# A change to a kernel

A Trainium2 kernel in raw Bass. Each change is traced through the code before it is run; then its result is given, and at the end why.

## The inputs

From the reference program:

~~~python
kernel_name = 'mk_macaron_d4_jaxref_r8_6fdff7'
~~~

The reference program's inputs, by name, type and shape:

~~~text
L0_attn_inputs: float32 [16, 256, 128]
L0_attn_key_param_tokens: float32 [512, 128]
L0_attn_value_param_tokens: float32 [512, 128]
L0_ffn_router_w: float32 [8, 128]
L0_ffn_w1: float32 [8, 256, 128]
L0_ffn_b1: float32 [8, 256]
L0_ffn_w2: float32 [8, 128, 256]
L0_ffn_b2: float32 [8, 128]
L1_attn_Wq: float32 [128, 128]
L1_attn_bq: float32 [128]
L1_attn_Wk: float32 [128, 128]
L1_attn_bk: float32 [128]
L1_attn_Wv: float32 [128, 128]
L1_attn_bv: float32 [128]
L1_attn_Wo: float32 [128, 128]
L1_attn_bo: float32 [128]
L1_ffn_Wr: float32 [128, 2]
L1_ffn_br: float32 [2]
L1_ffn_Wg: float32 [128, 8]
L1_ffn_bg: float32 [8]
L1_ffn_W1: float32 [8, 128, 512]
L1_ffn_b1: float32 [8, 512]
L1_ffn_W2: float32 [8, 512, 128]
L1_ffn_b2: float32 [8, 128]
L1_ffn_D1: float32 [128, 512]
L1_ffn_d1b: float32 [512]
L1_ffn_D2: float32 [512, 128]
L1_ffn_d2b: float32 [128]
L2_attn_Wq: float32 [128, 128]
L2_attn_Wk: float32 [128, 128]
L2_attn_Wv: float32 [128, 128]
L2_attn_Wo: float32 [128, 128]
L2_ffn_router_weight: float32 [16, 128]
L2_ffn_router_bias: float32 [16]
L2_ffn_w_gate: float32 [16, 64, 128]
L2_ffn_w_up: float32 [16, 64, 128]
L2_ffn_w_down: float32 [16, 128, 64]
L3_attn_Wq: float32 [128, 128]
L3_attn_Wk: float32 [128, 128]
L3_attn_Wv: float32 [128, 128]
L3_ffn_W1: float32 [512, 128]
L3_ffn_b1: float32 [512]
L3_ffn_W2: float32 [128, 512]
L3_ffn_b2: float32 [128]
~~~

## The kernel

This version passes the check below. Parts that the changes do not touch are left out, as marked.

~~~python
from contextlib import ExitStack
import numpy as np
import concourse.bass as bass
from concourse import mybir
F32 = mybir.dt.float32
F32R = mybir.dt.float32r
U32 = mybir.dt.uint32
BF16 = mybir.dt.bfloat16
ALU = mybir.AluOpType
ACT = mybir.ActivationFunctionType
AX = mybir.AxisListType
P = 128
D = 128
B, T = 16, 256
TOK = B * T
CH = 512
NT = CH // P
NC = TOK // CH
SEQ = CH // T
LN_EPS = 1e-5
NEG = -1e9
LOWEST = -3.0e38
HEADS = 16
HD = D // HEADS
GAMMA = 0.96875
FF0 = dict(kind="ffn", name="ff0", n=16, ne=8, act=ACT.Gelu, route="softmax", coef=0.5)
PAT = dict(kind="pattention", name="pat", n=4, ne=1, act=ACT.Gelu, route=None, coef=1.0)
FF1 = dict(kind="ffn", name="ff1", n=36, ne=9, act=ACT.Relu, route="softmax_dense", coef=0.5)
AT1 = dict(kind="attention", name="at1", n=0, ne=0, act=None, route=None, coef=1.0, heads=16, per=2)
GLU = dict(kind="glu", name="glu", n=8, ne=8, act=ACT.Silu, route="grouped", coef=0.5)
AT2 = dict(kind="attention", name="at2", n=0, ne=0, act=None, route=None, coef=1.0, heads=1, per=1)
FF3 = dict(kind="ffn", name="ff3", n=4, ne=1, act=ACT.Gelu, route=None, coef=0.5)
RET = dict(kind="retention", name="ret", n=0, ne=0, act=None, route=None, coef=1.0)
LAYERS = [FF0, PAT, FF0, FF1, AT1, FF1, GLU, AT2, GLU, FF3, RET, FF3]
def columns(parts):
    at, out = 0, {}
    for name, width in parts:
        out[name] = (at, width)
        at += width
    return out, at
W0_COLS, W0_N = columns([(f"{w}{e}", 256) for e in range(8) for w in ("w1_", "w2_")])
WS_COLS, WS_N = columns([("router0", D), ("router1", D), ("key", 512), ("value", 512),
                         ("wq1", D), ("wk1", D), ("wv1", D), ("wo1", D)])
WB_COLS, WB_N = columns([("w1", 36 * D), ("w2", 36 * D)])
WA_COLS, WA_N = columns([("gate", 8 * D), ("up", 8 * D), ("down", 8 * D), ("router2", D), ("sel2", 8 * D),
# ... lines 46 to 48 left out
B_PIECE = WB_N // (3 * NC)
A_PIECE = WA_N // NC
assert B_PIECE * 3 * NC == WB_N and A_PIECE * NC == WA_N
C_COLS, C_N = columns([("ident", P), ("iota", 16), ("bias2", 16), ("b1_0", 16), ("b2_0", 8),
                       ("b1_1", 36), ("b2_1", 9), ("b1_3", 4), ("b2_3", 1), ("rb0", 1), ("rb1", 1), ("rb2", 1),
                       ("bq", 1), ("bk", 1), ("bo", 1), ("bv", D), ("hmask", HEADS), ("cmask", P)])
HOOKS = ["stats", "z", "zT", "zsplit", "fin", "logits", "logitsT", "back", "r1", "rx", "r2a", "r2b", "r2c", "r2d", "cs", "cT"]
PE_AT = {"zT": 2, "logits": 5, "fin": 5, "back": 7}
TILE_AT = {"stats": 0, "z": 2, "zsplit": 5, "logitsT": 8, "fin": 8, "r1": 9, "rx": 11,
           "r2a": 11, "r2b": 12, "r2c": 14, "r2d": 14}
LAST_AT = {FF0["n"]: {"cs": 13, "cT": 15}, FF1["n"]: {"cs": 14, "cT": 17}}
DENSE_PE_AT = {"zT": 1, "fin": 2}
DENSE_TILE_AT = {"stats": 0, "z": 1, "zsplit": 3, "fin": 3}
GAIN_LAG, SCALE_LAG = 2, 2
R_STEPS = {"softmax": 13, "softmax_dense": 14, "grouped": 23}
TERNARY_STEPS = 14
R_BEFORE_EXP = {"softmax": 3, "softmax_dense": 3, "grouped": 1}
R_WIDTH = {"softmax": 8, "softmax_dense": 10, "grouped": 16}
FIRST = [("ws", 0, 256)] + [("w0", i * 512, 512) for i in range(8)] + [("ws", 256 + i * 512, 512) for i in range(3)]
START = ["stats", "z", "zsplit", 0, "logitsT", 1, 2, "r1", 3, 4, "rx", "r2a", 5, "r2b", 6, "r2c", 7, "r2d", 8, "cT", 9, 10, 11]
assert [i for i in START if isinstance(i, int)] == list(range(len(FIRST)))
GLU_AT = {"stats": 0, "z": 1, "zT": 1, "zsplit": 2, "logits": 2, "fin": 3, "logitsT": 3, "back": 3, "r1": 4, "rx": 4,
          "r2a": 4, "r2b": 5, "r2c": 5, "r2d": 6, "cs": 6, "cT": 6}
assert all(k < GLU["n"] - 1 for k in GLU_AT.values())
def twelve_sublayers(nc, x_in, w0, ws, wb, wa, w3, cst, sel, x_out, layers=LAYERS):
    NL = len(layers)
    with ExitStack() as ctx:
        def sb(name, shape, dt=F32):
            return ctx.enter_context(nc.sbuf_tensor(name, shape, dt))
        def sem(name):
            return ctx.enter_context(nc.semaphore(name))
        x = sb("x", [P, TOK])
        z_hi, z_lo = sb("z_hi", [P, 2, CH], F32R), sb("z_lo", [P, 2, CH], F32R)
        ws_hi, ws_lo = sb("ws_hi", [P, WS_N], F32R), sb("ws_lo", [P, WS_N], F32R)
        with nc.sbuf_tensor("values2", [P, NT, D], F32) as values2, nc.sbuf_tensor("turned_p2", [P, 2, 6 * P], F32) as turned_p2, \
                nc.sbuf_tensor("queries", [P, TOK], F32) as queries, nc.sbuf_tensor("moments", [P, 2, T], F32) as moments, \
                nc.sbuf_tensor("decay", [P, T], F32) as decay, nc.sbuf_tensor("states", [P, T], F32) as states, \
                nc.sbuf_tensor("states_t", [P, T], F32) as states_t, nc.sbuf_tensor("ternary", [P, 4, 512], F32) as ternary, \
                nc.sbuf_tensor("w3_hi", [P, W3_N], F32R) as w3_hi, nc.sbuf_tensor("w3_lo", [P, W3_N], F32R) as w3_lo:
            pass
        wb_hi, wb_lo = sb("wb_hi", [P, WB_N], F32R), sb("wb_lo", [P, WB_N], F32R)
        with nc.sbuf_tensor("w0_hi", [P, W0_N], F32R) as w0_hi, nc.sbuf_tensor("w0_lo", [P, W0_N], F32R) as w0_lo:
            pass
        with nc.sbuf_tensor("values1", [P, NT, HEADS * (D + HD)], F32) as values1, nc.sbuf_tensor("turned_p1", [P, 2, 6 * P], F32) as turned_p1:
# ... lines 93 to 95 left out
        stage = sb("stage", [P, 2, A_PIECE])
# ... lines 97 to 103 left out
        stats = sb("stats", [P, NT, 6])
# ... lines 105 to 126 left out
        cT = sb("cT", [32, 2, CH], F32R)
# ... lines 128 to 136 left out
        w_size = sb("w_size", [P, 8])
        def const(name, rows=P, lo=0, hi=None):
            a, w = C_COLS[name]
            return consts[0:rows, a + lo:a + (w if hi is None else hi)]
        ident = const("ident")
        bank = [ctx.enter_context(nc.psum_tensor(f"bank{i}", [P, CH], F32)) for i in range(8)]
# ... lines 143 to 148 left out
        first_piece_in = [sem("first_piece_in0"), sem("first_piece_in1")]
        first_piece_hi, first_piece_split = sem("first_piece_hi"), sem("first_piece_split")
# ... lines 151 to 180 left out
        def wait(eng, s, value):
            if isinstance(value, int) and value <= 0:
                return
            eng.wait_ge(s, value)
        def before(L, f):
            return sum(f(layers[i]) for i in range(L)) * NC
        TILES = [before(L, lambda y: y["n"] if y["kind"] in ("ffn",) else 0) for L in range(NL + 1)]
        ROUTED = [before(L, lambda y: 1 if y["route"] else 0) for L in range(NL + 1)]
        EXPERTS = [before(L, lambda y: y["ne"] if y["kind"] in ("ffn",) else 0) for L in range(NL + 1)]
        GAINS = [before(L, lambda y: y["ne"] if y["route"] else 0) for L in range(NL + 1)]
        ADDS = [before(L, lambda y: y["ne"] - 1 if y["kind"] == "ffn" and y["route"] else 0) for L in range(NL + 1)]
        PAIRS = [before(L, lambda y: y["n"] if y["kind"] == "glu" else 0) for L in range(NL + 1)]
        GLUS = [before(L, lambda y: 1 if y["kind"] == "glu" else 0) for L in range(NL + 1)]
        PATS = [before(L, lambda y: 1 if y["kind"] == "pattention" else 0) for L in range(NL + 1)]
        ATTS = [before(L, lambda y: 1 if y["kind"] == "attention" else 0) for L in range(NL + 1)]
        GROUPS = [before(L, lambda y: SEQ * y["heads"] // y["per"] if y["kind"] == "attention" else 0) for L in range(NL + 1)]
        RSTEPS = [before(L, lambda y: R_STEPS[y["route"]] if y["route"] else 0) for L in range(NL + 1)]
        class Job:
            def __init__(self, L, c, u, pair=0):
                self.L, self.c, self.u, self.pair, self.y = L, c, u, pair, layers[L]
                self.J = L * NC + c
                self.R = ROUTED[L] + c
                n, ne = self.y["n"], self.y["ne"]
                self.tiles = TILES[L] + c * n
                self.half_tiles = TILES[L] // 2 + c * (n // 2)
                self.experts = EXPERTS[L] + c * ne
                self.gains = GAINS[L] + c * ne
                self.adds = ADDS[L] + c * (ne - 1)
                self.rsteps = RSTEPS[L] + c * R_STEPS.get(self.y["route"], 0)
        def job_first(job):
            return isinstance(job.c, int) and job.c == 0
        def job_is_last(job):
            return job.L == NL - 1 and isinstance(job.c, int) and job.c == NC - 1
        def joined(job):
            return job.y["kind"] != "retention" and not job_first(job)
        def slot(job, k):
            return (k + (job.u if job.y["n"] % 3 else 0)) % 3
        def turn(job, e):
            return (e + (job.u if job.y["ne"] % 2 else 0)) % 2
        def tile_before(job, k):
            if k >= 3 or joined(job) and (job.y["n"] % 3 == 0 or job.u == 1):
                return job.tiles + k - 2
            return job.tiles
        def behind(job, prev, k, lag):
            if k >= lag:
                return job, k - lag
            if joined(job):
                return prev, prev.y["n"] + k - lag
            return None, 0
        def tail(job, after, lag):
            return 0 if after is not None and joined(after) else lag
        YT = [before(L, lambda y: 0 if y["kind"] == "ffn" and y["route"] else 1) for L in range(NL + 1)]
        def each_job(eng, main):
            for L in range(NL):
                def pair(c0, number):
                    for u in range(2):
                        c = c0 + u
                        job = Job(L, c, u, number)
                        if u == 1:
                            prev = Job(L, c0, 0)
                        elif isinstance(c0, int) and c0 == 0:
                            prev = Job(L - 1, NC - 1, 1) if L else None
                        else:
                            prev = Job(L, c0 - 1, 1)
                        if prev is not None and prev.y["kind"] == "retention":
                            prev = None
                        if isinstance(c, int) and c == NC - 1:
                            after = Job(L + 1, 0, 0) if L + 1 < NL else None
                        else:
                            after = Job(L, c + 1, 1 - u)
                        main(job, prev, after)
                pair(0, 0)
                with eng.Fori(1, NC // 2 - 1) as i:
                    pair(i * 2, i)
                pair(NC - 2, NC // 2 - 1)
        def hook_names(after):
            names = list(HOOKS) if after is not None else ["fin"]
            return names if after is None or after.y["route"] else names[:5]
        def spread(names, points):
            out = [[] for _ in range(points)]
            for i, h in enumerate(names):
                out[min(points - 1, i * points // len(names))].append(h)
            return out
        def retention_hooks(job, after):
            names = hook_names(after)
            return (names[:4], names[4:]) if after is not None and after.L == job.L else ([], names)
        def attention_hooks(job, after):
            groups = SEQ * job.y["heads"] // job.y["per"]
            names = hook_names(after)
            if groups == 2:
                return [[h for h in names[:5] if h != "fin"], ["fin"]], names[5:]
            return spread(names[:5], groups), names[5:]
        def hooks_at(job, after, places):
            names = hook_names(after)
            n = job.y["n"]
            if job.y["kind"] == "glu":
                at = GLU_AT
            elif job.y["route"]:
                at = {**places, **LAST_AT[n]}
            else:
                at = DENSE_PE_AT if places is PE_AT else DENSE_TILE_AT
            return [[h for h in names if at.get(h) == k] for k in range(n)]
        def weights(job, part, k):
            name = job.y["name"]
            if name == "ff0":
                a = W0_COLS[f"{part}_{k // 2}"][0] + (k % 2) * P
                return w0_hi[:, a:a + P], w0_lo[:, a:a + P]
            if name == "ff3":
                a = (0 if part == "w1" else 512) + k * P
                return w3_hi[:, a:a + P], w3_lo[:, a:a + P]
            if name == "ff1":
                a = WB_COLS[part][0] + k * P
                return wb_hi[:, a:a + P], wb_lo[:, a:a + P]
            raise ValueError(name)
        def small(name, lo=0, hi=None):
            a, w = WS_COLS[name]
            s = slice(a + lo, a + (w if hi is None else hi))
            return ws_hi[:, s], ws_lo[:, s]
        def late(name, lo=0, hi=None):
            a, w = WA_COLS[name]
            s = slice(a + lo, a + (w if hi is None else hi))
            return wa_hi[:, s], wa_lo[:, s]
        def router(job):
            return {"ff0": lambda: small("router0"), "ff1": lambda: small("router1"),
                    "glu": lambda: late("router2")}[job.y["name"]]()
        def pat_rows(t):
            return hidden[:, t, :] if t < 3 else gain[:, 0, :]
        def pat_out(after):
            return bank[7] if after is not None and joined(after) else bank[0]
        def glu_bank(which, k):
            return bank[2 * (k % 2) + which]
        def normalised():
            return lgT[:, :]
        def attention_buffers(job):
            return (values1, turned_p1) if job.y["heads"] > 1 else (values2, turned_p2)
        block = ctx.enter_context(nc.Block())
        @block.sync
        def _(sp):
# ... lines 319 to 324 left out
            for i, (src, at, n) in enumerate(FIRST):
                if i >= 2:
                    sp.wait_ge(first_piece_split, i - 1)
                sp.dma_start(stage[:, i % 2, 0:n], {"ws": ws, "w0": w0}[src][:, at:at + n]).then_inc(first_piece_in[i % 2], 16)
                if i == 1:
                    sp.dma_start(xv[:, NT:, :], xd[:, NT:, :]).then_inc(rest_in, 16)
            if NL > 3:
                sp.wait_ge(first_piece_split, len(FIRST))
                for n in range(2):
                    sp.dma_start(stage[:, n, 0:B_PIECE], wb[:, n * B_PIECE:(n + 1) * B_PIECE]).then_inc(piece_in[n], 16)
                with sp.Fori(1, 3 * NC // 2) as i:
                    for u in range(2):
# ... lines 337 to 339 left out
            if NL > 6:
                for n in range(NC):
                    sp.wait_ge(piece_split, 3 * NC + n - 1)
                    sp.dma_start(stage[:, n % 2, 0:A_PIECE], wa[:, n * A_PIECE:(n + 1) * A_PIECE]).then_inc(piece_in[n % 2], 16)
                for n in range(2):
                    sp.wait_ge(piece_split, 4 * NC + n - 1)
                    sp.dma_start(stage[:, n, 0:512], w3[:, n * 512:(n + 1) * 512]).then_inc(piece_in[n], 16)
            sp.wait_ge(x_done, NL * NC)
            sp.dma_start(od, xv).then_inc(x_stored, 16)
            sp.wait_ge(x_stored, 16)
        @block.gpsimd
        def _(pool):
# ... lines 352 to 359 left out
            def rstd_of(job):
                pool.wait_ge(mean_done, job.J + 1)
                nc.gpsimd.tensor_tensor(var_eps[:, :], mean_var[:, :, 1], eps[:, :], ALU.add).then_inc(eps_added, 1)
                pool.wait_ge(eps_added, job.J + 1)
                wait(pool, z_done, job.J)
                nc.gpsimd.tensor_tensor(rstd[:, :], var_eps[:, :], minus_half[:, :], ALU.pow).then_inc(rstd_done, 1)
            def split_piece(number, slot, of_slot, hi, lo, n):
                w = stage[:, slot, 0:n]
                pool.wait_ge(piece_in[slot], of_slot * 16)
                nc.gpsimd.tensor_copy(hi, w).then_inc(piece_hi, 1)
                pool.wait_ge(piece_hi, number + 1)
                nc.gpsimd.tensor_tensor(lo, w, hi.bitcast(F32), ALU.subtract).then_inc(piece_split, 1)
            def weights_ahead(job):
                if job.L < 3 and NL > 3:
                    at = bass.ds(job.J * B_PIECE, B_PIECE)
                    split_piece(job.J, job.u, (job.L * NC // 2) + job.pair + 1, wb_hi[:, at], wb_lo[:, at], B_PIECE)
                if job.L == 5 and NL > 6:
                    at = bass.ds(job.c * A_PIECE, A_PIECE)
                    split_piece(job.c + 3 * NC, job.u, (3 * NC // 2) + job.pair + 1, wa_hi[:, at], wa_lo[:, at], A_PIECE)
            def add_expert(job, e):
                pool.wait_ge(scaled_done, job.gains + e + 1)
                if e == 1:
                    wait(pool, turned, job.J)
                    a = scaled[:, turn(job, 0), :]
                else:
                    pool.wait_ge(added, job.adds + e - 1)
                    a = yT[:, :]
                nc.gpsimd.tensor_tensor(yT[:, :], a, scaled[:, turn(job, e), :], ALU.add).then_inc(added, 1)
            def main(job, prev, after):
                y = job.y
                if y["kind"] == "ffn":
                    per = y["n"] // y["ne"]
                    hooks = hooks_at(job, after, TILE_AT)
                    for k in range(y["n"] + tail(job, after, SCALE_LAG)):
                        of, tile = behind(job, prev, k, SCALE_LAG)
                        if y["route"] and of is not None and tile % per == per - 1 and tile >= per:
                            add_expert(of, tile // per)
                        if k < y["n"] and "stats" in hooks[k]:
                            rstd_of(after)
                        if k == min(4, y["n"] - 1):
                            weights_ahead(job)
                elif y["kind"] == "pattention":
                    pool.wait_ge(pa_squares, (PATS[job.L] + job.c) * NT + NT)
                    nc.gpsimd.tensor_tensor(norm[:, :], norm[:, :], per_key[:, :], ALU.mult).then_inc(pa_mean, 1)
                    pool.wait_ge(pa_mean, PATS[job.L] + job.c + 1)
                    nc.gpsimd.tensor_tensor(norm[:, :], norm[:, :], minus_half[:, :], ALU.pow).then_inc(pa_norm, 1)
                    if after is not None:
                        rstd_of(after)
                    weights_ahead(job)
                elif y["kind"] == "attention":
                    keys_of_heads(job, after)
                elif y["kind"] == "retention":
# ... lines 412 to 423 left out
            def keys_of_heads(job, after):
# ... lines 425 to 427 left out
                G = GROUPS[job.L] + job.c * groups
# ... lines 429 to 446 left out
        def _(act):
            def hook(h, after):
                if h == "zsplit":
                    act.wait_ge(zT_done, after.J + 1)
                    nc.scalar.activation(z_hi[:, after.u, :], turn_bank[:, :], ACT.Copy).then_inc(zhi_done, 1)
                elif h == "logitsT":
                    act.wait_ge(logits_done, after.R + 1)
                    bias = {"ff0": "rb0", "ff1": "rb1", "glu": "rb2"}[after.y["name"]]
                    nc.scalar.activation(lgT[0:32, :], route_bank[0:32, :], ACT.Identity,
                                         bias=const(bias, 32)).then_inc(lgT_done, 1)
                elif h == "rx":
                    route = after.y["route"]
                    w = R_WIDTH[route]
                    act.wait_ge(route_step, after.rsteps + R_BEFORE_EXP[route])
                    src = lg if route == "grouped" else masked
                    nc.scalar.activation(ex[:, :, 0:w], src[:, :, 0:w],
                                         ACT.Sigmoid if route == "grouped" else ACT.Exp).then_inc(exp_done, 1)
                elif h == "cT":
                    act.wait_ge(csT_done, after.R + 1)
                    nc.scalar.activation(cT[:, after.u, :], route_bank[0:32, :], ACT.Copy).then_inc(cT_done, 1)
            def tile(job, k):
                y = job.y
                act.wait_ge(up_done, job.tiles + k + 1)
                wait(act, lo_done, tile_before(job, k))
                m = slot(job, k)
                bias = const({"ff0": "b1_0", "ff1": "b1_1", "ff3": "b1_3"}[y["name"]], P, k, k + 1)
                nc.scalar.activation(hidden[:, m, :], h_bank[m][:, :], y["act"], bias=bias).then_inc(act_done, 1)
                if k % 2 == 0:
                    act.wait_ge(act_done, job.tiles + k + 1)
                    nc.scalar.activation(h_hi[:, m, :], hidden[:, m, :], ACT.Copy).then_inc(hi_by_act, 1)
            def gain_of(job, e):
                act.wait_ge(gain_mm, job.gains + e + 1)
                wait(act, scaled_done, job.gains + e - 1)
                nc.scalar.activation(gain[:, turn(job, e), :], gain_bank[:, :], ACT.Copy).then_inc(gain_done, 1)
            def main(job, prev, after):
                y = job.y
                if y["kind"] == "ffn":
                    per = y["n"] // y["ne"]
                    hooks = hooks_at(job, after, TILE_AT)
                    for k in range(y["n"] + tail(job, after, GAIN_LAG)):
                        if k < y["n"]:
                            tile(job, k)
                        of, at = behind(job, prev, k, GAIN_LAG)
                        if y["route"] and of is not None and at % per == 0:
                            gain_of(of, at // per)
                        if k < y["n"]:
                            for h in hooks[k]:
                                hook(h, after)
                elif y["kind"] == "pattention":
                    n0 = PATS[job.L] + job.c
                    hooks = spread(hook_names(after), 6)
                    for h in hooks[0]:
                        hook(h, after)
                    def squares(n0):
                        for t in range(NT):
                            act.wait_ge(pa_logits, n0 * NT + t + 1)
                            if t == 0:
                                wait(act, pa_norm, n0)
                                wait(act, pa_turned, n0 * NT)
                                wait(act, pa_gelu, n0 * NT)
                            nc.scalar.activation(pat_rows(t), bank[t][:, :], ACT.Square,
                                                 accum_out=norm[:, t:t + 1]).then_inc(pa_squares, 1)
# ... lines 509 to 515 left out
                    for k in range(4):
                        act.wait_ge(pa_turned, n0 * NT + k + 1)
                        nc.scalar.activation(h_hi[:, k % 3, :], bank[4 + k % 2][:, :], ACT.Copy).then_inc(pa_hi, 1)
                        for h in hooks[2 + k]:
                            hook(h, after)
# ... lines 521 to 529 left out
                elif y["kind"] == "retention":
# ... lines 531 to 533 left out
                    wait(act, rt_kv, job.c)
                    nc.scalar.activation(gain[:, 0, :], bank[0][:, :], ACT.Copy).then_inc(rt_keys, 1)
                    act.wait_ge(rt_proj, job.c * 3 + 2)
                    nc.scalar.activation(h_hi[:, 0, :], bank[1][:, :], ACT.Copy).then_inc(rt_vhi, 1)
                    act.wait_ge(rt_proj, job.c * 3 + 3)
                    nc.scalar.activation(queries[:, bass.ds(job.c * CH, CH)], bank[2][:, :], ACT.Copy).then_inc(rt_queries, 1)
                    for names in retention_hooks(job, after):
                        for h in names:
                            hook(h, after)
                elif y["kind"] == "glu":
                    n0 = PAIRS[job.L] + job.c * y["n"]
                    hooks = hooks_at(job, after, None)
                    for k in range(y["n"]):
# ... lines 547 to 551 left out
                        act.wait_ge(gain_mm, job.gains + k + 1)
                        nc.scalar.activation(gain[:, k % 2, :], gain_bank[:, :], ACT.Copy).then_inc(gain_done, 1)
                        if k >= 1:
                            glu_split(n0, k - 1)
# ... lines 556 to 559 left out
            def glu_split(n0, k):
                act.wait_ge(glu_h, n0 + k + 1)
                nc.scalar.activation(h_hi[:, k % 3, :], hidden[:, k % 3, :], ACT.Copy).then_inc(glu_hi, 1)
            def attention(job, after):
                y = job.y
                heads, per = y["heads"], y["per"]
                groups = SEQ * heads // per
                A = ATTS[job.L] + job.c
                G = GROUPS[job.L] + job.c * groups
# ... lines 569 to 572 left out
                def queries_keys(job):
                    for i, name in enumerate(("bq", "bk")):
                        act.wait_ge(at_proj, (ATTS[job.L] + job.c) * 3 + i + 1)
                        if heads > 1:
                            nc.scalar.activation(scaled[:, i, :], bank[i][:, :], ACT.Identity, bias=const(name)).then_inc(at_qk, 1)
                        else:
                            nc.scalar.activation(scaled[:, i, :], bank[i][:, :], ACT.Copy).then_inc(at_qk, 1)
                if not joined(job):
                    queries_keys(job)
                def turned_out(g):
                    act.wait_ge(at_turned, G + g + 1)
                    wait(act, at_pv, G + g - 1)
                    nc.scalar.activation(turned_p[:, g % 2, 0:2 * per * P], bank[4][:, 0:2 * per * P], ACT.Copy).then_inc(at_out_a, 1)
                for g in range(groups):
                    b, hp = g // (groups // SEQ), g % (groups // SEQ)
# ... lines 588 to 606 left out
                    queries_keys(after)
                act.wait_ge(at_pv, G + groups)
                wait(act, turned, job.J)
                nc.scalar.activation(yT[:, :], bank[7][:, :], ACT.Copy).then_inc(at_raw, 1)
                act.wait_ge(at_back, A + 1)
                nc.scalar.activation(h_hi[:, 0, :], bank[5][:, :], ACT.Copy).then_inc(at_hi, 1)
                for h in late_hooks:
                    hook(h, after)
            act.wait_ge(consts_in, 16)
            act.wait_ge(const_ready, 1)
            for h in START:
                if isinstance(h, int):
                    src, at, n = FIRST[h]
                    act.wait_ge(first_piece_in[h % 2], 16 * (h // 2 + 1))
                    nc.scalar.activation({"ws": ws_hi, "w0": w0_hi}[src][:, at:at + n], stage[:, h % 2, 0:n],
                                         ACT.Copy).then_inc(first_piece_hi, 1)
                else:
                    hook(h, Job(0, 0, 0))
            each_job(act, main)
        @block.vector
        def _(dve):
            routing = []
            def hook(h, prev, after):
                if h == "fin" and prev is not None:
                    dve.wait_ge(turned, prev.J + 1)
                    at = bass.ds(prev.c * CH, CH)
                    nc.vector.scalar_tensor_tensor(out=x[:, at], in0=turn_bank[:, :], scalar=prev.y["coef"],
                                                   in1=x[:, at], op0=ALU.mult, op1=ALU.add).then_inc(x_done, 1)
                elif h == "stats":
                    if after.L:
                        wait(dve, x_done, after.J - NC + 1)
                    elif isinstance(after.c, int) and after.c == 0:
                        dve.wait_ge(first_in, 16)
                    else:
                        dve.wait_ge(rest_in, 16)
                    wait(dve, mean_done, after.J)
                    for t in range(NT):
                        ins = nc.vector.bn_stats(stats[:, t, :], x[:, bass.ds(after.c * CH + t * D, D)])
                    ins.then_inc(stats_done, 1)
                    dve.wait_ge(stats_done, after.J + 1)
                    wait(dve, z_done, after.J)
                    carry_wait()
                    for t in range(NT):
                        ins = nc.vector.bn_aggr(mean_var[:, t, :], stats[:, t, :])
                    ins.then_inc(mean_done, 1)
                elif h == "z":
                    dve.wait_ge(rstd_done, after.J + 1)
                    wait(dve, zT_done, after.J)
                    for t in range(NT):
                        ins = nc.vector.tensor_scalar(z_tok[:, t, :], x[:, bass.ds(after.c * CH + t * D, D)],
                                                      mean_var[:, t, 0:1], rstd[:, t:t + 1], ALU.subtract, ALU.mult)
                    ins.then_inc(z_done, 1)
                elif h == "zsplit":
                    dve.wait_ge(zhi_done, after.J + 1)
                    nc.vector.tensor_tensor(z_lo[:, after.u, :], turn_bank[:, :], z_hi[:, after.u, :].bitcast(F32),
                                            ALU.subtract).then_inc(zlo_done, 1)
                elif h == "r1":
                    route_first(after)
                elif h == "r2a":
                    routing.append(route_second(after))
                    next(routing[-1])
                elif h in ("r2b", "r2c"):
                    next(routing[-1])
                elif h == "r2d":
                    assert next(routing[-1], None) is None
            def carry_wait():
                nc.vector.tensor_copy(waited[:, :], minus_half[:, 0:1])
            def stepper(job, start):
                count = [start]
                def step(ins):
                    count[0] += 1
                    ins.then_inc(route_step, 1)
                    dve.wait_ge(route_step, job.rsteps + count[0])
                return step, count
            def over(a, w):
                return a.broadcast_to([P, NT, w])
# ... lines 683 to 698 left out
            def chosen(step, values, w, out, k):
                carry_wait()
                for t in range(NT):
                    ins = nc.vector.max_index(at8[:, t, :], top8[:, t, :], values[:, t, :])
                step(ins)
                step(nc.vector.tensor_copy(at8f[:, :, :], at8[:, :, :]))
                iota = const("iota", P, 0, w)
                for t in range(NT):
                    ins = nc.vector.tensor_tensor(hit[:, t, 0:w, 0:k], iota.rearrange("p (w o) -> p w o", o=1).broadcast_to([P, w, k]),
                                                  at8f[:, t:t + 1, 0:k].broadcast_to([P, w, k]), ALU.is_equal)
                step(ins)
                step(nc.vector.tensor_reduce(out, hit[:, :, 0:w, 0:k], AX.X, ALU.add))
            def route_second(job):
# ... lines 712 to 767 left out
                nc.vector.tensor_copy(cs[:, :, 0:16], cs_r[:, :, :].bitcast(F32))
                step(nc.vector.tensor_tensor(cs[:, :, 16:32], cw[:, :, :], cs_r[:, :, :].bitcast(F32), ALU.subtract))
                assert count[0] == R_STEPS[kind], (kind, count[0])
            def tile(job, k):
                m = slot(job, k)
                if k % 2 == 0:
                    dve.wait_ge(hi_by_act, job.half_tiles + k // 2 + 1)
                else:
                    dve.wait_ge(act_done, job.tiles + k + 1)
                    nc.vector.tensor_copy(h_hi[:, m, :], hidden[:, m, :]).then_inc(hi_by_dve, 1)
                    dve.wait_ge(hi_by_dve, job.half_tiles + k // 2 + 1)
                nc.vector.tensor_tensor(h_lo[:, m, :], hidden[:, m, :], h_hi[:, m, :].bitcast(F32),
                                        ALU.subtract).then_inc(lo_done, 1)
            def scale_expert(job, e):
                y = job.y
                dve.wait_ge(y_done, job.experts + e + 1)
                b2 = const({"ff0": "b2_0", "ff1": "b2_1", "ff3": "b2_3"}[y["name"]], P, e, e + 1)
                if y["route"]:
                    dve.wait_ge(gain_done, job.gains + e + 1)
                    wait(dve, added, job.adds + (e - 1 if e < 2 else max(e - 2, 1)))
                    m = turn(job, e)
                    nc.vector.scalar_tensor_tensor(out=scaled[:, m, :], in0=y_bank[m][:, :], scalar=b2,
                                                   in1=gain[:, m, :], op0=ALU.add, op1=ALU.mult).then_inc(scaled_done, 1)
                else:
                    wait(dve, turned, job.J)
                    nc.vector.tensor_scalar(yT[:, :], y_bank[turn(job, e)][:, :], b2, None, ALU.add).then_inc(yT_done, 1)
            def main(job, prev, after):
                y = job.y
                if y["kind"] == "ffn":
                    per = y["n"] // y["ne"]
                    hooks = hooks_at(job, after, TILE_AT)
                    for k in range(y["n"] + tail(job, after, SCALE_LAG)):
                        if k < y["n"]:
                            tile(job, k)
                        of, at = behind(job, prev, k, SCALE_LAG)
                        if of is not None and at % per == per - 1:
                            scale_expert(of, at // per)
                        if k < y["n"]:
                            for h in hooks[k]:
                                hook(h, prev, after)
                elif y["kind"] == "pattention":
                    n0 = PATS[job.L] + job.c
                    hooks = spread(hook_names(after), 6)
                    for i in range(2):
                        for h in hooks[i]:
                            hook(h, prev, after)
                    for k in range(4):
                        dve.wait_ge(pa_hi, n0 * NT + k + 1)
                        nc.vector.tensor_tensor(h_lo[:, k % 3, :], bank[4 + k % 2][:, :], h_hi[:, k % 3, :].bitcast(F32),
                                                ALU.subtract).then_inc(pa_lo, 1)
                        for h in hooks[2 + k]:
                            hook(h, prev, after)
                    dve.wait_ge(pa_y, n0 + 1)
                    wait(dve, turned, job.J)
                    nc.vector.tensor_copy(yT[:, :], pat_out(after)[:, :]).then_inc(yT_done, 1)
                elif y["kind"] == "attention":
                    if y["heads"] == 1 and isinstance(job.c, int) and job.c == 0:
                        ternary_weights()
                    attention(job, prev, after)
# ... lines 827 to 846 left out
            def glu_out(job):
                dve.wait_ge(glu_y, GLUS[job.L] + job.c + 1)
                wait(dve, turned, job.J)
                nc.vector.tensor_copy(yT[:, :], bank[4][:, :]).then_inc(yT_done, 1)
            def glu_split(n0, k):
                dve.wait_ge(glu_hi, n0 + k + 1)
                nc.vector.tensor_tensor(h_lo[:, k % 3, :], hidden[:, k % 3, :], h_hi[:, k % 3, :].bitcast(F32),
                                        ALU.subtract).then_inc(glu_lo, 1)
            def ternary_weights():
                count = [0]
                def step(ins):
                    count[0] += 1
                    ins.then_inc(ternary_step, 1)
                    dve.wait_ge(ternary_step, count[0])
# ... lines 861 to 877 left out
            def retention(job, prev, after):
# ... lines 879 to 885 left out
                dve.wait_ge(rt_vhi, c + 1)
                nc.vector.tensor_tensor(h_lo[:, 0, :], bank[1][:, :], h_hi[:, 0, :].bitcast(F32), ALU.subtract).then_inc(rt_vlo, 1)
                for h in within[2:]:
                    hook(h, prev, after)
# ... lines 890 to 902 left out
            def retention_end(job):
# ... lines 904 to 911 left out
                with dve.Fori(0, NC) as c:
                    J = job.L * NC + c
# ... lines 914 to 921 left out
            def attention(job, prev, after):
# ... lines 923 to 925 left out
                A = ATTS[job.L] + job.c
                G = GROUPS[job.L] + job.c * groups
# ... lines 928 to 932 left out
                def values_out(job):
                    dve.wait_ge(at_proj, (ATTS[job.L] + job.c) * 3 + 3)
                    for t in range(NT):
                        src = bank[2][:, t * P:(t + 1) * P]
                        if heads > 1:
                            out = values[:, t, :].rearrange("p (h s) -> p h s", h=HEADS)[:, :, 0:HD]
                            ins = nc.vector.tensor_tensor(out, src.rearrange("p (h s) -> p h s", h=HEADS),
                                                          const("bv").rearrange("p (h s) -> p h s", h=HEADS), ALU.add)
                        else:
                            ins = nc.vector.tensor_copy(values[:, t, :], src)
                    ins.then_inc(at_v, 1)
                if not joined(job):
                    values_out(job)
                def turned_out(g):
                    dve.wait_ge(at_turned, G + g + 1)
                    wait(dve, at_pv, G + g - 1)
                    nc.vector.tensor_copy(turned_p[:, g % 2, 2 * per * P:3 * per * P], bank[5][:, 0:per * P]).then_inc(at_out_d, 1)
# ... lines 950 to 979 left out
                dve.wait_ge(at_hi, A + 1)
                nc.vector.tensor_tensor(h_lo[:, 0, :], bank[5][:, :], h_hi[:, 0, :].bitcast(F32), ALU.subtract).then_inc(at_lo, 1)
                dve.wait_ge(at_y, A + 1)
                if heads > 1:
# ... lines 984 to 987 left out
                    hook(h, prev, after)
            dve.wait_ge(const_ready, 1)
            dve.wait_ge(consts_in, 16)
            dve.wait_ge(sel_in, 16)
            nc.vector.tensor_copy(sel1[:, :, :].rearrange("p e m -> p (e m)"),
                                  hidden[0:32, :, :].rearrange("p a n -> p (a n)")[:, 0:9 * P]).then_inc(sel_ready, 1)
            nc.vector.tensor_copy(ident_b[:, :], ident)
            nc.vector.tensor_copy(cmask_b[:, :], const("cmask"))
            nc.vector.tensor_copy(ones_r[:, :], ones[:, :]).then_inc(setup_done, 1)
            first = Job(0, 0, 0)
            for h in START:
                if isinstance(h, int):
                    src, at, n = FIRST[h]
                    hi, lo = {"ws": (ws_hi, ws_lo), "w0": (w0_hi, w0_lo)}[src]
                    dve.wait_ge(first_piece_hi, h + 1)
                    nc.vector.tensor_tensor(lo[:, at:at + n], stage[:, h % 2, 0:n], hi[:, at:at + n].bitcast(F32),
                                            ALU.subtract).then_inc(first_piece_split, 1)
                else:
                    hook(h, None, first)
            each_job(dve, main)
            last = Job(NL - 1, NC - 1, 1)
            hook("fin", last, None)
        @block.tensor
        def _(pe):
            def product(out, w, z, start, stop):
                (w_hi, w_lo), (a_hi, a_lo) = w, z
                nc.tensor.matmul(out, w_hi, a_hi, start=start, stop=False)
                nc.tensor.matmul(out, w_hi, a_lo, start=False, stop=False)
                return nc.tensor.matmul(out, w_lo, a_hi, start=False, stop=stop)
            def hook(h, prev, after):
                if h == "fin" and prev is not None:
                    if prev.y["kind"] == "ffn" and prev.y["route"]:
                        pe.wait_ge(added, prev.adds + prev.y["ne"] - 1)
                    else:
                        pe.wait_ge(yT_done, YT[prev.L] + prev.c + 1)
                    pe.wait_ge(zlo_done, prev.J + (3 if after is not None else 1 if job_is_last(prev) else 2))
                    for t in range(NT):
                        ins = nc.tensor.transpose(turn_bank[:, t * P:(t + 1) * P], yT[:, t * P:(t + 1) * P], ident)
                    ins.then_inc(turned, 1)
                elif h == "zT":
                    pe.wait_ge(z_done, after.J + 1)
                    if after.y["kind"] == "retention" and not job_first(after):
                        pe.wait_ge(x_done, after.L * NC - (isinstance(after.c, int) and after.c == 1))
                    else:
                        wait(pe, x_done, after.J - 2)
                    for t in range(NT):
                        ins = nc.tensor.transpose(turn_bank[:, t * P:(t + 1) * P], z_tok[:, t, :], ident)
                    ins.then_inc(zT_done, 1)
                elif h == "logits":
                    pe.wait_ge(zlo_done, after.J + 1)
                    wait(pe, cT_done, after.R)
                    product(route_bank[:, :], router(after), z_of(after), True, True).then_inc(logits_done, 1)
                elif h == "back":
                    pe.wait_ge(const_ready, 1)
                    pe.wait_ge(lgT_done, after.R + 1)
                    for t in range(NT):
                        ins = nc.tensor.transpose(route_bank[:, t * P:(t + 1) * P], lgT[:, t * P:(t + 1) * P], ident)
                    ins.then_inc(back_done, 1)
                elif h == "cs":
                    pe.wait_ge(route_step, after.rsteps + R_STEPS[after.y["route"]])
                    for t in range(NT):
                        ins = nc.tensor.transpose(route_bank[0:32, t * P:(t + 1) * P], cs[:, t, :], ident)
                    ins.then_inc(csT_done, 1)
            def z_of(job):
                return z_hi[:, job.u, :], z_lo[:, job.u, :]
            def up(job, k):
                first_piece(job, k)
                wait(pe, act_done, tile_before(job, k))
                product(h_bank[slot(job, k)][:, :], weights(job, "w1", k), z_of(job), True, True).then_inc(up_done, 1)
            def first_piece(job, k):
                if job.L == 0 and isinstance(job.c, int) and job.c == 0 and k % 2 == 0:
                    pe.wait_ge(first_piece_split, 2 + k // 2)
            def gain_bc(job, e):
                wait(pe, gain_done, job.gains + e)
                nc.tensor.matmul(gain_bank[:, :], sel1[:, e, :], cT[:, job.u, :], start=True, stop=True).then_inc(gain_mm, 1)
            def down(job, k):
                per = job.y["n"] // job.y["ne"]
# ... lines 1065 to 1151 left out
            def quiet(job):
                if isinstance(job.c, int) and job.c == 0:
                    before_ = layers[job.L - 1]
                    if before_["kind"] == "ffn" and before_["route"]:
                        pe.wait_ge(scaled_done, GAINS[job.L])
                        pe.wait_ge(added, ADDS[job.L])
                    else:
                        wait(pe, yT_done, YT[job.L])
            def z_tile(job, t):
                return z_hi[:, job.u, t * P:(t + 1) * P], z_lo[:, job.u, t * P:(t + 1) * P]
            def pattention(job, prev, after):
                n0 = PATS[job.L] + job.c
                hooks = spread(hook_names(after), 6)
                if isinstance(job.c, int) and job.c == 0:
                    pe.wait_ge(first_piece_split, len(FIRST))
                quiet(job)
                wait(pe, yT_done, YT[job.L] + job.c)
                out = pat_out(after)
                def logits(job):
                    for t in range(NT):
                        product(bank[t][:, :], z_tile(job, t), small("key"), True, True).then_inc(pa_logits, 1)
                def down(k):
                    pe.wait_ge(pa_lo, n0 * NT + k + 1)
                    ins = product(out[:, :], small("value", k * P, (k + 1) * P), (h_hi[:, k % 3, :], h_lo[:, k % 3, :]), k == 0, k == 3)
                    if k == 3:
                        ins.then_inc(pa_y, 1)
# ... lines 1178 to 1200 left out
            def glu(job, prev, after):
# ... lines 1202 to 1206 left out
                def pair(job, k):
                    wait(pe, glu_uv, PAIRS[job.L] + job.c * n + k - 1)
                    product(glu_bank(0, k)[:, :], late("gate", k * P, (k + 1) * P), z_of(job), True, True)
                    product(glu_bank(1, k)[:, :], late("up", k * P, (k + 1) * P), z_of(job), True, True).then_inc(glu_mm, 1)
                def weigh(job, k):
                    wait(pe, gain_done, job.gains + k)
                    sel = late("sel2", k * P, (k + 1) * P)[0]
                    nc.tensor.matmul(gain_bank[:, :], sel[0:32, :], cT[:, job.u, :], start=True, stop=True).then_inc(gain_mm, 1)
                if not joined(job):
                    pair(job, 0)
# ... lines 1217 to 1239 left out
            def attention(job, prev, after):
# ... lines 1241 to 1243 left out
                A = ATTS[job.L] + job.c
                G = GROUPS[job.L] + job.c * groups
# ... lines 1246 to 1249 left out
                def queries_keys(job):
                    pe.wait_ge(zlo_done, job.J + 1)
                    product(bank[0][:, :], w("wq" + n), z_of(job), True, True).then_inc(at_proj, 1)
                    product(bank[1][:, :], w("wk" + n), z_of(job), True, True).then_inc(at_proj, 1)
                def values_of(job):
                    for t in range(NT):
                        ins = product(bank[2][:, t * P:(t + 1) * P], z_tile(job, t), w("wv" + n), True, True)
                    ins.then_inc(at_proj, 1)
                def scores(job, g):
                    b = g // (groups // SEQ)
                    A = ATTS[job.L] + job.c
                    G = GROUPS[job.L] + job.c * groups
# ... lines 1262 to 1279 left out
                def turn(g):
                    pe.wait_ge(at_probs, G + g + 1)
                    wait(pe, at_out_a, G + g)
                    wait(pe, at_out_d, G + g)
                    probs = hidden[:, :, :].rearrange("p a n -> p (a n)").rearrange("p (s n) -> p s n", s=2)[:, g % 2, :]
                    for h in range(per):
                        nc.tensor.transpose(bank[4][:, 2 * h * P:(2 * h + 1) * P], probs[:, h * P:(h + 1) * P], ident)
                        at = per * P + h * 2 * P
                        nc.tensor.transpose(bank[4][:, (2 * h + 1) * P:(2 * h + 2) * P], probs[:, at:at + P], ident)
                        ins = nc.tensor.transpose(bank[5][:, h * P:(h + 1) * P], probs[:, at + P:at + 2 * P], ident)
                    ins.then_inc(at_turned, 1)
# ... lines 1291 to 1346 left out
            def job_routed(job):
                return ROUTED[job.L]
# ... lines 1349 to 1351 left out
            hook("zT", None, first)
            pe.wait_ge(first_piece_split, 1)
            for h in ("logits", "back"):
                hook(h, None, first)
            each_job(pe, main)
            hook("fin", Job(NL - 1, NC - 1, 1), None)
def kernel(**inputs):
    import concourse.bacc as _bacc
    from concourse.bass_utils import run_bass_kernel_spmd as _run
    nc = _bacc.Bacc("TRN2", target_bir_lowering=False, num_devices=1)
    arrays = lay_out({k: np.asarray(v) for k, v in inputs.items()})
    args = [nc.dram_tensor(n, a.shape, F32, kind="ExternalInput").ap() for n, a in arrays.items()]
    args.append(nc.dram_tensor("x_out", (B, T, D), F32, kind="ExternalOutput").ap())
    twelve_sublayers(nc, *args)
    r = _run(nc, [arrays], core_ids=[0])
    return r.results[0]["x_out"]
def lay_out(i):
    def hidden_tiles(w):
        w = w.reshape(-1, P, D)
        return w.transpose(1, 0, 2).reshape(P, -1)
    w1, w2 = i["L0_ffn_w1"], i["L0_ffn_w2"]
    w0 = np.concatenate([a for e in range(8) for a in (w1[e].T, hidden_tiles(w2[e].T))], axis=1)
    zero = np.zeros((P, P), np.float32)
    def router(*ws):
        w = np.concatenate(ws, axis=1)
        return np.concatenate([w, zero[:, w.shape[1]:]], axis=1)
    ws = np.concatenate([router(i["L0_ffn_router_w"].T), router(i["L1_ffn_Wg"], i["L1_ffn_Wr"]),
                         i["L0_attn_key_param_tokens"].T, hidden_tiles(i["L0_attn_value_param_tokens"]),
                         i["L1_attn_Wq"].T, i["L1_attn_Wk"].T, i["L1_attn_Wv"].T, i["L1_attn_Wo"].T], axis=1)
# ... lines 1381 to 1421 left out
~~~

## The check

Each version is built for the chip and then run in the instruction-level simulator with its race detector on. The run must end, and the outputs must be finite and agree with the reference within bounds. A version can fail by a data race, a semaphore race, a deadlock, NaN or inf, wrong values, a read of memory that it has not written, or a refusal by the build. The simulator fills memory that was never written with NaN and refuses most reads of bytes that still belong to an earlier tile. The race detector takes semaphore waits and drains, with what follows from them, as order. Queue order serves between TensorE's matmuls and transposes, except in the row-tile case below; on another engine it does not order a compute instruction's write after an earlier compute instruction's read, whatever the distance. It also counts as data races, when nothing orders them, two engines on one PSUM bank and 32-partition quadrant, reads included; two matmuls from different row tiles of one tiling mode into one bank and quadrant; and two Pool instructions in which different Q7 cores both read or both write the same 16 partitions, the cores being counted from each operand's start partition. A wait on an engine's compute instruction covers its earlier compute instructions. Most reads of SBUF or PSUM bytes last written under another tensor's name are refused, padding included.

## Change 1, to the kernel above

~~~diff
--- before.py
+++ after.py
@@ -65,8 +65,8 @@
 R_BEFORE_EXP = {"softmax": 3, "softmax_dense": 3, "grouped": 1}
 R_WIDTH = {"softmax": 8, "softmax_dense": 10, "grouped": 16}
 FIRST = [("ws", 0, 256)] + [("w0", i * 512, 512) for i in range(8)] + [("ws", 256 + i * 512, 512) for i in range(3)]
-START = ["stats", "z", "zsplit", 0, "logitsT", 1, 2, "r1", 3, 4, "rx", "r2a", 5, "r2b", 6, "r2c", 7, "r2d", 8, "cT", 9, 10, 11]
-assert [i for i in START if isinstance(i, int)] == list(range(len(FIRST)))
+START = ["stats", "z", "zsplit", 0, "logitsT", 1, 2, "r1", 3, "rx", "r2a", 4, "r2b", "r2c", "r2d", "cT"]
+PIECE_AFTER_TILE = {2 * i - 9: i for i in range(5, len(FIRST))}
 GLU_AT = {"stats": 0, "z": 1, "zT": 1, "zsplit": 2, "logits": 2, "fin": 3, "logitsT": 3, "back": 3, "r1": 4, "rx": 4,
           "r2a": 4, "r2b": 5, "r2c": 5, "r2d": 6, "cs": 6, "cT": 6}
 assert all(k < GLU["n"] - 1 for k in GLU_AT.values())
@@ -396,7 +396,7 @@
                             add_expert(of, tile // per)
                         if k < y["n"] and "stats" in hooks[k]:
                             rstd_of(after)
-                        if k == min(4, y["n"] - 1):
+                        if k == (y["n"] - 1 if job.L == 0 and job_first(job) else min(4, y["n"] - 1)):
                             weights_ahead(job)
                 elif y["kind"] == "pattention":
                     pool.wait_ge(pa_squares, (PATS[job.L] + job.c) * NT + NT)
@@ -474,6 +474,11 @@
                 if k % 2 == 0:
                     act.wait_ge(act_done, job.tiles + k + 1)
                     nc.scalar.activation(h_hi[:, m, :], hidden[:, m, :], ACT.Copy).then_inc(hi_by_act, 1)
+            def first_piece(i):
+                src, at, n = FIRST[i]
+                act.wait_ge(first_piece_in[i % 2], 16 * (i // 2 + 1))
+                nc.scalar.activation({"ws": ws_hi, "w0": w0_hi}[src][:, at:at + n], stage[:, i % 2, 0:n],
+                                     ACT.Copy).then_inc(first_piece_hi, 1)
             def gain_of(job, e):
                 act.wait_ge(gain_mm, job.gains + e + 1)
                 wait(act, scaled_done, job.gains + e - 1)
@@ -492,6 +497,8 @@
                         if k < y["n"]:
                             for h in hooks[k]:
                                 hook(h, after)
+                            if job.L == 0 and job_first(job) and k in PIECE_AFTER_TILE:
+                                first_piece(PIECE_AFTER_TILE[k])
                 elif y["kind"] == "pattention":
                     n0 = PATS[job.L] + job.c
                     hooks = spread(hook_names(after), 6)
@@ -616,10 +623,7 @@
             act.wait_ge(const_ready, 1)
             for h in START:
                 if isinstance(h, int):
-                    src, at, n = FIRST[h]
-                    act.wait_ge(first_piece_in[h % 2], 16 * (h // 2 + 1))
-                    nc.scalar.activation({"ws": ws_hi, "w0": w0_hi}[src][:, at:at + n], stage[:, h % 2, 0:n],
-                                         ACT.Copy).then_inc(first_piece_hi, 1)
+                    first_piece(h)
                 else:
                     hook(h, Job(0, 0, 0))
             each_job(act, main)
@@ -778,6 +782,12 @@
                     dve.wait_ge(hi_by_dve, job.half_tiles + k // 2 + 1)
                 nc.vector.tensor_tensor(h_lo[:, m, :], hidden[:, m, :], h_hi[:, m, :].bitcast(F32),
                                         ALU.subtract).then_inc(lo_done, 1)
+            def first_piece(i):
+                src, at, n = FIRST[i]
+                hi, lo = {"ws": (ws_hi, ws_lo), "w0": (w0_hi, w0_lo)}[src]
+                dve.wait_ge(first_piece_hi, i + 1)
+                nc.vector.tensor_tensor(lo[:, at:at + n], stage[:, i % 2, 0:n], hi[:, at:at + n].bitcast(F32),
+                                        ALU.subtract).then_inc(first_piece_split, 1)
             def scale_expert(job, e):
                 y = job.y
                 dve.wait_ge(y_done, job.experts + e + 1)
@@ -805,6 +815,8 @@
                         if k < y["n"]:
                             for h in hooks[k]:
                                 hook(h, prev, after)
+                            if job.L == 0 and job_first(job) and k in PIECE_AFTER_TILE:
+                                first_piece(PIECE_AFTER_TILE[k])
                 elif y["kind"] == "pattention":
                     n0 = PATS[job.L] + job.c
                     hooks = spread(hook_names(after), 6)
@@ -997,11 +1009,7 @@
             first = Job(0, 0, 0)
             for h in START:
                 if isinstance(h, int):
-                    src, at, n = FIRST[h]
-                    hi, lo = {"ws": (ws_hi, ws_lo), "w0": (w0_hi, w0_lo)}[src]
-                    dve.wait_ge(first_piece_hi, h + 1)
-                    nc.vector.tensor_tensor(lo[:, at:at + n], stage[:, h % 2, 0:n], hi[:, at:at + n].bitcast(F32),
-                                            ALU.subtract).then_inc(first_piece_split, 1)
+                    first_piece(h)
                 else:
                     hook(h, None, first)
             each_job(dve, main)
~~~

### Trace

1. Hunks in order.
 - `START` keeps pieces 0 to 4 only. `PIECE_AFTER_TILE = {2 * i - 9: i ...}` is {1:5, 3:6, 5:7, 7:8, 9:9, 11:10, 13:11}. The assert goes.
 - Pool: `weights_ahead` of job L=0, c=0 moves from k=4 to k=15 (`piece_in`, `piece_hi`, `piece_split`, `wb_hi`, `wb_lo`, `stage`).
 - ACT: `first_piece(i)` is factored out (`first_piece_in`, `first_piece_hi`, `stage`, `ws_hi`, `w0_hi`). It is called in the first job after tile k's hooks, and in the `START` loop.
 - DVE: the same for `first_piece_hi`, `first_piece_split`, `ws_lo`, `w0_lo`.

2. Names and scope. ACT's and DVE's `first_piece` are local to their block functions and defined before `each_job` and the `START` loop run. PE has its own `first_piece(job, k)` in another function. Inside the helper, `src, at, n` are locals, so `of, at` in `main` is not overwritten. Bodies equal the removed lines with `h` renamed `i`. Operands stay SBUF to SBUF, all from partition 0.

3. Is every piece still processed once and in order? `START` integers: 0, 1, 2, 3, 4; then 5 to 11 at k=1, 3, ..., 13, all below n=16. Total 12, ascending on both engines, so `first_piece_hi, i + 1` and `first_piece_split` count the same pieces as before. `job.L == 0 and job_first(job)` needs an int c of 0, so only `pair(0, 0)` with u=0 matches; the `Fori` trips have expression c.

4. Does PE read a weight before its split? `up` for even k does `pe.wait_ge(first_piece_split, 2 + k // 2)`. Expert e=k//2 lies in piece e+1, and a count of e+2 covers it. k=0: 2 (piece 1, in `START`). k=6: 5 (piece 4, in `START`). k=8: 6, piece 5, after tile 1. k=14: 9, piece 8, after tile 7. The w2 half is in the same 512 columns. DVE's split follows its wait on `first_piece_hi`, so ACT's hi write is covered too. This closes.

5. Can that wait deadlock? Piece i is made after tile 2i-9 and needed by `up` at 2i-2, seven tiles later. A tile on ACT needs `up_done` for its own k only; how far PE runs ahead is partly left out, but `up` at k waits on `act_done` of `job.tiles + k - 2` for k>=3, so `up(8)` waits for act tile 5 anyway, well past tile 1. Before `up(3)` ACT must leave `START`, where split already reaches 5. No cycle.

6. `START` interleave. ACT's work: zsplit, 0, logitsT, 1, 2, 3, rx, 4, cT. DVE's: stats, z, zsplit, 0, 1, 2, r1, 3, r2a, 4, r2b, r2c, r2d. DVE's piece 3 waits ACT's piece 3, which stands before rx. ACT's rx waits `route_step` 3 from r1, which precedes piece 3 on DVE. DVE's piece 4 waits ACT's piece 4, behind rx, whose r1 is done. cT waits `csT_done`; PE's `cs` needs all 13 routing steps, which DVE reaches without pieces beyond 4. Where PE places its first `cs` is left out; any `up` before it is k<=2, asking for split at most 3. Closes.

7. DMA and stage slots. SP loads piece i after `first_piece_split >= i - 1`. Piece 5 goes to slot 1 after 4 splits, which include piece 3, slot 1's last reader. Piece 11 goes to slot 1 after 10 splits, including piece 9. ACT waits 16*(i//2+1): piece 5 asks 48 on slot 1, after pieces 1, 3 and 5; piece 11 asks 96. The next load of a slot cannot start before the current piece's split, so no other increment can fill the count. ACT's reads are covered through `first_piece_hi`. The Trainium skill's DMA page demands the full 16 with one in-flight buffer per semaphore; that holds.

8. In-job ordering between ACT and DVE: could DVE step k, waiting on ACT's piece at k, form a ring? ACT at k=1: tile 1, then piece 5, with no gain since `at`=-1 has no job. ACT's `lo_done` wait is for k-2 tiles, finished at DVE step k-3. k=5: ACT's zsplit precedes piece 7; it needs zT, which needs DVE's z at step 2. DVE's zsplit waits `zhi_done`, then piece 7. k=9: DVE does r1 before piece 9. k=11: ACT's rx needs r1 of step 9, then piece 10; DVE's r2a precedes its piece 10. k=13: no ACT hook at that step, piece 11; r2d on DVE is at 14. Gains on ACT fall at even k and wait `scaled_done` of earlier DVE steps. No ring.

9. Pool: job 0 at k=15. Without the move, at k=4 it would wait `piece_in[0]` >= 16, which SP raises only after 12 splits, i.e. DVE step 13; that step's `scale_expert` needs `added`, which Pool would not have supplied. At k=15 Pool first does `add_expert(6)` (tile 13), which waits for DVE step 15 in any case. SP has then met split 12 and issued both wb pieces. `split_piece(0, 0, 1, ...)` waits 16, then goes on. Expert 7 is added in job 1 at k=1, after this. `rstd_of(after)` stays at k=0. Job 1 has `weights_ahead` at k=4, piece 1 in slot 1, also loaded. `number + 1` counts stay 1, 2, ... . SP's loop waits inside the `Fori` are left out in part but untouched. Closes.

10. `stage` handed to wb: SP's `sp.wait_ge(first_piece_split, len(FIRST))` stands behind the last DVE and ACT reads. Closes.

11. Orders lost with pieces 5 to 11 leaving `START`. DVE's wait for ACT past cT: DVE's tile 0 waits `hi_by_act` 1, which ACT issues after cT, so it is regained. `hidden` was staging for `sel1`: ACT's first write waits `up_done`, from a PE that waited split 2, issued after DVE's copy; a wait on an engine's compute instruction covers its earlier compute instructions. `route_bank` for job 1: PE waits `cT_done` 1. `turn_bank` for job 1: `z_done` 2 comes from DVE after its first zsplit, itself after ACT's `zhi_done`. Closes.

12. Later readers. `router0` and `router1` are columns 0 to 255 of ws, piece 0, still split first. key, value and the attention weights lie in pieces 9 to 11; `pattention` waits `first_piece_split, len(FIRST)` in its c=0 job, and layers after it follow on PE. `up(3)`'s `act_done` wait puts PE past cT.

13. Weighing. No fault found. The riskiest places are the late split of piece 5 against `up(8)`, closed by `pe.wait_ge(first_piece_split, 2 + k // 2)` with piece 5 made after tile 1, and Pool's wait on the first wb piece, closed by the move to `y["n"] - 1`. The forecast is that the version passes.

Verdict before the run: it passes the check (chance of passing: 93 in 100).

### Result

The version passed the check.

## Why change 1 passed

A near version deadlocked:

~~~text
DeadlockException: Deadlock detected!
simulate(): machine quiescent with 14 timeline(s) still parked — deadlock:
  Core 0: DVE waits for PL, PL waits for SP, SP waits for DVE.
  The program has branches, so an instruction said to be still to come may never run.
  Core 0: DVE is stuck at I-9592 (TensorScalarPtr, kernel.py:799): added (Sem139) is 0 and must be >= 1. PL I-151 (TensorTensor, kernel.py:387) would add 1, but comes 2 instructions after I-147, where PL is stuck; 179 more instructions would add to it.
  Core 0: PL is stuck at I-147 (TensorCopy, kernel.py:3
~~~

From that version to this one:

~~~diff
--- before.py
+++ after.py
@@ -397,5 +397,5 @@
                         if k < y["n"] and "stats" in hooks[k]:
                             rstd_of(after)
-                        if k == min(4, y["n"] - 1):
+                        if k == (y["n"] - 1 if job.L == 0 and job_first(job) else min(4, y["n"] - 1)):
                             weights_ahead(job)
                 elif y["kind"] == "pattention":
~~~

The change moves pieces 5 to 11 into job 0, so the twelfth `first_piece_split` comes at DVE step 13. SP loads the first `wb` piece only after `sp.wait_ge(first_piece_split, len(FIRST))`, and Pool waits for that load in `weights_ahead`. The easiest break is therefore Pool reaching `weights_ahead` too early.

The line that keeps it right is `k == (y["n"] - 1 if job.L == 0 and job_first(job) ...)`, which puts the wait at k=15. By then Pool has done `add_expert` 1 to 6. The last of these needs DVE's `scale_expert(6)`, which follows piece 11 on DVE. All twelve splits are then behind, and SP can go on.

The near version kept k=4. There Pool waits on `piece_in[0]` before `add_expert(1)`, which comes at k=5. DVE's `scale_expert(2)`, at step 7, waits `added` >= 1. By then DVE has split pieces 0 to 7, eight of twelve. The message says "DVE waits for PL, PL waits for SP, SP waits for DVE", with `added` 0 and needing 1. This matches the code, although the message is cut before it prints the semaphore that Pool waits on and SP's own wait.

The rule comes from the code: an engine works its queue in order, so a wait placed ahead of an add withholds that add. What a chip does with either version was not run.

The trace in hindsight. The forecast was right. Step 9 decided it: it named the ring through SP's twelve splits and the move to k=15. It placed DVE's block at step 13, where `scale_expert(5)` needs `added` 3. The near run stops earlier, at `added` >= 1, which by the code is `scale_expert(2)` at step 7.

Step 8 is false in "`at`=-1 has no job": `behind` returns `None, 0`, so `at` is 0, and `of is not None` stops the gain. Step 9 is false in "issued both wb pieces": only the twelve splits are ordered before that point, and Pool's own `piece_in` wait covers the load.

Step 5's "needed by `up` at 2i-2" holds for pieces 5 to 8 only: pieces 9 to 11 hold `ws` columns, which no `up` of job 0 reads.

Step 6's three routing steps inside r1 rest on the left-out `route_first`; PE's first `cs` and SP's loop waits were left out too. The pass settles those for the simulator.

To carry over. When work that reads a shared staging buffer is moved later on an engine, check each engine that waits for the buffer's next load: nothing it issues behind that wait may be needed by the moved work.
